# Rescheduled start-up and main loop of the raw-Bass groupnorm attention kernel: filler matmuls on the tensor engine, the K projection's two halves split, DMAs moved between queues

A Trainium2 kernel in raw Bass, reviewed for correctness before it was run.

## The reference

~~~python
import numpy as np
import jax
import jax.numpy as jnp
def _softmax(x, axis=-1):
    return jax.nn.softmax(x, axis=axis)
def _gelu(x):
    return jax.nn.gelu(x, approximate=True)
def _silu(x):
    return jax.nn.silu(x)
def _sigmoid(x):
    return jax.nn.sigmoid(x)
def _layernorm(x, axis=-1, eps=1e-05):
    m = jnp.mean(x, axis=axis, keepdims=True)
    v = jnp.var(x, axis=axis, keepdims=True)
    return (x - m) / jnp.sqrt(v + eps)
def _scatter_add(tgt, idx, src, axis=0):
    return tgt.at[idx].add(src)
def _segment_sum(src, seg, n):
    return jax.ops.segment_sum(src, seg, n)
kernel_name = 'mk_conv_seq_d1_conv_nchw256_r4_e1305b'
def setup_inputs(seed: int=0):
    np.random.seed(seed)
    _w = jnp.asarray
    def _rec_inputs():
        import jax
        import jax.numpy as jnp
        _gk = jax.random.key(seed)
        x = -0.0002928 + 1 * jax.random.normal(jax.random.fold_in(_gk, 1), (4, 64, 16, 16), jnp.float32)
        return x
    x = _rec_inputs()
    def _L0_conv_setup():
        import jax, jax.numpy as jnp
        import numpy as np
        NUM_HEADS = 4
        NUM_GROUPS = 8
        EPS = 1e-05
        key = jax.random.key(seed)
        ks = jax.random.split(key, 4)
        B, C, H, W = (4, 64, 16, 16)
        x = jax.random.normal(ks[0], (B, C, H, W), dtype=jnp.float32)
        gn_w = jnp.ones((C,), dtype=jnp.float32)
        gn_b = jnp.zeros((C,), dtype=jnp.float32)
        w_qkv = jax.random.normal(ks[1], (3 * C, C), dtype=jnp.float32) * (1.0 / np.sqrt(C))
        b_qkv = jnp.zeros((3 * C,), dtype=jnp.float32)
        w_proj = jax.random.normal(ks[2], (C, C), dtype=jnp.float32) * (1.0 / np.sqrt(C))
        b_proj = jnp.zeros((C,), dtype=jnp.float32)
        return {'x': x, 'gn_w': gn_w, 'gn_b': gn_b, 'w_qkv': w_qkv, 'b_qkv': b_qkv, 'w_proj': w_proj, 'b_proj': b_proj}
    _L0_conv_all = _L0_conv_setup()
    _L0_conv_in = {k: v for k, v in _L0_conv_all.items() if k in ('gn_w', 'gn_b', 'w_qkv', 'b_qkv', 'w_proj', 'b_proj')}
    del _L0_conv_all
    return {'x': x, 'L0_conv_gn_w': _L0_conv_in['gn_w'], 'L0_conv_gn_b': _L0_conv_in['gn_b'], 'L0_conv_w_qkv': _L0_conv_in['w_qkv'], 'L0_conv_b_qkv': _L0_conv_in['b_qkv'], 'L0_conv_w_proj': _L0_conv_in['w_proj'], 'L0_conv_b_proj': _L0_conv_in['b_proj']}
def reference(x, L0_conv_gn_w, L0_conv_gn_b, L0_conv_w_qkv, L0_conv_b_qkv, L0_conv_w_proj, L0_conv_b_proj):
    import jax
    import jax.numpy as jnp
    def _L0_conv_ref(x, gn_w, gn_b, w_qkv, b_qkv, w_proj, b_proj):
        import jax, jax.numpy as jnp
        import numpy as np
        NUM_HEADS = 4
        NUM_GROUPS = 8
        EPS = 1e-05
        B, C, H, W = x.shape
        N = H * W
        nh = NUM_HEADS
        dh = C // nh
        xg = x.reshape(B, NUM_GROUPS, C // NUM_GROUPS, N)
        mu = jnp.mean(xg, axis=(2, 3), keepdims=True)
        var = jnp.var(xg, axis=(2, 3), keepdims=True)
        h = ((xg - mu) * jax.lax.rsqrt(var + EPS)).reshape(B, C, N)
        h = h * gn_w[None, :, None] + gn_b[None, :, None]
        qkv = jnp.einsum('oc,bcn->bon', w_qkv, h) + b_qkv[None, :, None]
        q, k, v = jnp.split(qkv, 3, axis=1)
        q = q.reshape(B, nh, dh, N)
        k = k.reshape(B, nh, dh, N)
        v = v.reshape(B, nh, dh, N)
        scores = jnp.einsum('bhdi,bhdj->bhij', q, k) / jnp.sqrt(jnp.array(dh, dtype=x.dtype))
        attn = jax.nn.softmax(scores, axis=-1)
        out = jnp.einsum('bhij,bhdj->bhdi', attn, v).reshape(B, C, N)
        out = jnp.einsum('oc,bcn->bon', w_proj, out) + b_proj[None, :, None]
        return x + out.reshape(B, C, H, W)
    def _gn(v, G=32, eps=1e-05):
        B_, C_, H_, W_ = v.shape
        g = v.reshape(B_, G, C_ // G, H_, W_)
        m = jnp.mean(g, axis=(2, 3, 4), keepdims=True)
        s = jnp.var(g, axis=(2, 3, 4), keepdims=True)
        return ((g - m) / jnp.sqrt(s + eps)).reshape(v.shape)
    def _ln_c(v, eps=1e-06):
        m = jnp.mean(v, axis=1, keepdims=True)
        s = jnp.var(v, axis=1, keepdims=True)
        return (v - m) / jnp.sqrt(s + eps)
    def _ln_t(v, eps=1e-05):
        m = jnp.mean(v, axis=-1, keepdims=True)
        s = jnp.var(v, axis=-1, keepdims=True)
        return (v - m) / jnp.sqrt(s + eps)
    def _to_tokens(v):
        B_, C_, H_, W_ = v.shape
        return v.reshape(B_, C_, H_ * W_).transpose(0, 2, 1)
    def _from_tokens(t, like):
        B_, C_, H_, W_ = like.shape
        return t.transpose(0, 2, 1).reshape(B_, C_, H_, W_)
    x = _L0_conv_ref(x, L0_conv_gn_w, L0_conv_gn_b, L0_conv_w_qkv, L0_conv_b_qkv, L0_conv_w_proj, L0_conv_b_proj)
    return x
_drawn_inputs = setup_inputs
def setup_inputs(seed=0):
    import zlib
    import numpy as np
    out = dict(_drawn_inputs(seed))
    spreads = {'L0_conv_gn_w': (1.0, 0.2),
     'L0_conv_gn_b': (0.0, 0.1),
     'L0_conv_b_qkv': (0.0, 0.1),
     'L0_conv_b_proj': (0.0, 0.1)}
    factors = {}
    for name, (base, spread) in spreads.items():
        noise = np.random.default_rng([zlib.crc32(name.encode()), seed]).standard_normal(out[name].shape)
        drawn = base * np.exp(spread * noise) if base else spread * noise
        out[name] = jnp.asarray(drawn.astype(out[name].dtype))
    for name, factor in factors.items():
        out[name] = (out[name] * factor).astype(out[name].dtype)
    return out
~~~

## The kernel before

This version passed the check below.

~~~python
from contextlib import ExitStack
import concourse.bass as bass
from concourse import mybir
ALU = mybir.AluOpType
ACT = mybir.ActivationFunctionType
AX_X = mybir.AxisListType.X
F32 = mybir.dt.float32
F16 = mybir.dt.float16
def groupnorm_attention(
    nc: bass.Bass,
    x: bass.AP,
    gn_w: bass.AP,
    gn_b: bass.AP,
    w_qkv: bass.AP,
    b_qkv: bass.AP,
    w_proj: bass.AP,
    b_proj: bass.AP,
    out: bass.AP,
):
    P = 128
    B, C, HH, WW = x.shape
    N = HH * WW
    NH = 4
    D = C // NH
    GROUPS = 8
    GC = C // GROUPS
    EPS = 1e-5
    SCALE = 1.0 / float(D) ** 0.5
    T = B // 2
    NT = N // P
    Q = P // NH
    MS = 64.0
    RS = 2
    RT = 2
    RP = 8
    assert C * 2 == P and D * 2 == Q and N == 2 * P and B == 4
    x_v = x.rearrange("(t p) c h w -> (p c) t (h w)", p=2)
    out_v = out.rearrange("(t p) c h w -> (p c) t (h w)", p=2)
    WR = 3 * C // 2
    with ExitStack() as ctx:
        def sb(name, shape, dt):
            return ctx.enter_context(nc.sbuf_tensor(name, shape, dt))
        def psum(name, cols):
            return ctx.enter_context(nc.psum_tensor(name, [P, cols], F32))
        def sem(name):
            return ctx.enter_context(nc.semaphore(name))
        x_sb = sb("x_sb", [P, T, N], F32)
        w_rows = sb("w_rows", [WR, 2, C], F32)
        wp_rows = sb("wp_rows", [C, C], F32)
        gn_rows = sb("gn_rows", [2, 2, C], F32)
        bh_rows = sb("bh_rows", [2, NH, 2, D], F32)
        bc_rows = sb("bc_rows", [2, 2, C], F32)
        ident = sb("ident", [P, P], F32)
        ident16 = sb("ident16", [P, P], F16)
        minus16 = sb("minus16", [P, P], F16)
        group_avg = sb("group_avg", [P, P], F32)
        minus_half = sb("minus_half", [P, T], F32)
        half_cols = sb("half_cols", [P, 3], F32)
        gn_c = sb("gn_c", [P, 2], F32)
        b_h = sb("b_h", [P, 2], F32)
        b_c = sb("b_c", [P, 2], F32)
        kb = sb("kb", [P, 2], F32)
        w16 = sb("w16", [P, 2, 5 * C], F16)
        wp_t = sb("wp_t", [C, C], F32)
        bn = sb("bn", [P, T, 6], F32)
        st = sb("st", [P, 3, T], F32)
        gst = sb("gst", [P, 3, T], F32)
        msq = sb("msq", [P, T], F32)
        ex = sb("ex", [P, T], F32)
        ve = sb("ve", [P, T], F32)
        rstd = sb("rstd", [P, T], F32)
        ga = sb("ga", [P, T], F32)
        mga = sb("mga", [P, T], F32)
        gb = sb("gb", [P, T], F32)
        hn = sb("hn", [P, T, N], F32)
        h16 = sb("h16", [P, B, N], F16)
        q_hi = sb("q_hi", [P, B, N], F16)
        q_lom = sb("q_lom", [P, B, N], F16)
        k_hi2 = sb("k_hi2", [P, 2, N], F16)
        k_all = sb("k_all", [P, B, 2, N], F16)
        k_head = sb("k_head", [P, B, NH, 2, N], F16)
        v_sb = sb("v_sb", [P, B, NT, NH, Q], F32)
        mx = sb("mx", [P, B, NT, NH], F32)
        m_cols = sb("m_cols", [P, 2, NT, P], F16)
        probs = sb("probs", [P, RP, NT * N], F32)
        o_sb = sb("o_sb", [P, B, N], F32)
        rden = sb("rden", [P, B, NT * NH], F32)
        o_n = sb("o_n", [P, B, NT * NH, D], F32)
        ont_sb = sb("ont_sb", [C, B, N], F32)
        y_sb = sb("y_sb", [P, T, N], F32)
        ps_s = psum("ps_s", RS * 512)
        ps_t = psum("ps_t", RT * 512)
        ps_q = [psum(f"ps_q{i}", 512) for i in range(2)]
        ps_k = psum("ps_k", 512)
        ps_o = psum("ps_o", 512)
        x_in = [sem(f"x_in{t}") for t in range(T)]
        wqkv_in = sem("wqkv_in")
        wproj_in = sem("wproj_in")
        gn_in = sem("gn_in")
        bh_in = sem("bh_in")
        bc_in = sem("bc_in")
        ident_set = sem("ident_set")
        const_set = sem("const_set")
        pool_chain = sem("pool_chain")
        zeros_set = sem("zeros_set")
        mz_set = sem("mz_set")
        ones_set = sem("ones_set")
        bh_set = sem("bh_set")
        dve_chain = sem("dve_chain")
        wt_done = sem("wt_done")
        gnt_done = sem("gnt_done")
        bt_done = sem("bt_done")
        wpt_done = sem("wpt_done")
        gnc_set = sem("gnc_set")
        bc_set = sem("bc_set")
        wp_set = sem("wp_set")
        const16_set = sem("const16_set")
        whi_set = sem("whi_set")
        w16_set = sem("w16_set")
        st_set = sem("st_set")
        gst_done = sem("gst_done")
        ve_set = sem("ve_set")
        rstd_set = sem("rstd_set")
        hn_set = sem("hn_set")
        gb_set = sem("gb_set")
        hhi_set = sem("hhi_set")
        h16_set = sem("h16_set")
        q_done = sem("q_done")
        k_done = sem("k_done")
        qhi_set = sem("qhi_set")
        k2_set = sem("k2_set")
        k1_set = sem("k1_set")
        khead_set = sem("khead_set")
        v_done = sem("v_done")
        v_set = sem("v_set")
        kd_set = [sem(f"kd_set{b}") for b in range(1, B)]
        s_done = sem("s_done")
        max_done = sem("max_done")
        mcols_set = sem("mcols_set")
        m_done = sem("m_done")
        qlom_set = sem("qlom_set")
        t_done = sem("t_done")
        exp_done = sem("exp_done")
        pv_done = sem("pv_done")
        o_set = sem("o_set")
        ot_done = sem("ot_done")
        on_set = sem("on_set")
        ont_done = sem("ont_done")
        ont_set = sem("ont_set")
        y_done = sem("y_done")
        fin_set = sem("fin_set")
        out_done = sem("out_done")
        def half(b):
            return slice((b % 2) * C, (b % 2) * C + C)
        def quad(h):
            return slice(h * Q, h * Q + Q)
        wt_qk = ps_t[:, 0:2 * C].rearrange("p (g d) -> p g d", d=D).unsqueeze(2).to_broadcast([P, 2 * NH, 2, D])
        wt_v = ps_t[:, 2 * C:3 * C]
        def w_part(part, v):
            if v:
                return w16[:, part, 4 * C:5 * C]
            return w16[:, part, 0:4 * C].rearrange("p (g r d) -> p g r d", r=2, d=D)
        block = ctx.enter_context(nc.Block())
        @block.sync
        def _(sp):
            sp.dma_start(x_sb[:, 0, :], x_v[:, 0, :]).then_inc(x_in[0], 16)
            sp.dma_start(x_sb[:, 1, :], x_v[:, 1, :]).then_inc(x_in[1], 16)
            sp.dma_start(w_rows[:], w_qkv.rearrange("(t p) c -> p t c", t=2)).then_inc(wqkv_in, 16)
            for i in range(2):
                src = b_qkv[i * C:i * C + C].rearrange("(a h d) -> a h d", a=1, h=NH)
                sp.dma_start(bh_rows[i:i + 1], src.unsqueeze(2).to_broadcast([1, NH, 2, D])).then_inc(bh_in, 16)
            sp.dma_start(wp_rows[:], w_proj).then_inc(wproj_in, 16)
            for i, src in enumerate((b_qkv[2 * C:3 * C], b_proj)):
                sp.dma_start(bc_rows[i:i + 1], src.rearrange("(a c) -> a c", a=1).unsqueeze(1).to_broadcast([1, 2, C])
                             ).then_inc(bc_in, 16)
            for b in range(1, B):
                sp.wait_ge(k1_set, b + 1)
                sp.wait_ge(k2_set, b + 1)
                sp.wait_ge(zeros_set, b)
                for h in range(NH):
                    sp.dma_start(k_head[quad(h), b, h, :, :], k_all[quad(h), b, :, :]).then_inc(kd_set[b - 1], 16)
            for t in range(T):
                sp.wait_ge(fin_set, 2 * t + 2)
                sp.dma_start(out_v[:, t, :], y_sb[:, t, :]).then_inc(out_done, 16)
            sp.wait_ge(out_done, 16 * T)
        @block.gpsimd
        def _(pool):
            n = [0]
            def link(ins):
                n[0] += 1
                ins.then_inc(pool_chain, 1)
                pool.wait_ge(pool_chain, n[0])
            for i, src in enumerate((gn_w, gn_b)):
                pool.dma_start(gn_rows[i:i + 1], src.rearrange("(a c) -> a c", a=1).unsqueeze(1).to_broadcast([1, 2, C])
                               ).then_inc(gn_in, 16)
            link(nc.gpsimd.memset(ident[:], 0.0))
            nc.gpsimd.affine_select(out=ident[:], in_=ident[:], compare_op=ALU.not_equal, fill=1.0, base=0,
                                    pattern=[[-1, P]], channel_multiplier=1).then_inc(ident_set, 1)
            link(nc.gpsimd.memset(group_avg[:], 1.0 / GC))
            ga_v = group_avg[:].rearrange("p (g c) -> p g c", c=GC)
            link(nc.gpsimd.affine_select(out=ga_v, in_=ga_v, compare_op=ALU.is_ge, fill=0.0, base=0,
                                         pattern=[[-GC, P // GC], [0, GC]], channel_multiplier=1))
            link(nc.gpsimd.affine_select(out=ga_v, in_=ga_v, compare_op=ALU.is_ge, fill=0.0, base=GC - 1,
                                         pattern=[[GC, P // GC], [0, GC]], channel_multiplier=-1))
            nc.gpsimd.memset(minus_half[:], -0.5).then_inc(const_set, 1)
            pool.wait_ge(ve_set, 1)
            nc.gpsimd.tensor_tensor(rstd[:], ve[:], minus_half[:], ALU.pow).then_inc(rstd_set, 1)
            nc.gpsimd.memset(m_cols[:].rearrange("p a t n -> p (a t n)").bitcast(F32), 0.0).then_inc(mz_set, 1)
            nc.gpsimd.memset(v_sb[:].rearrange("p b t h e -> p (b t h) e")[:, :, D:Q], 1.0).then_inc(ones_set, 1)
            for b in range(1, B):
                nc.gpsimd.memset(k_head[:, b].rearrange("p h b n -> p (h b n)").bitcast(F32), 0.0).then_inc(zeros_set, 1)
        @block.tensor
        def _(pe):
            def scores(b, h):
                u = b * NH + h
                if b == 0:
                    pe.wait_ge(khead_set, u + 1)
                elif h == 0:
                    pe.wait_ge(kd_set[b - 1], 16 * NH)
                pe.wait_ge(qhi_set, b + 1)
                if u >= RS:
                    pe.wait_ge(max_done, u - RS + 1)
                for qt in range(NT):
                    r = (u % RS) * 512 + qt * N
                    mm = nc.tensor.matmul(ps_s[:, r:r + N], q_hi[:, b, qt * P:qt * P + P], k_head[:, b, h, 0, :],
                                          start=True, stop=True)
                mm.then_inc(s_done, 1)
            def scores_t(b, h):
                u = b * NH + h
                if h == 0:
                    pe.wait_ge(qlom_set, b + 1)
                if u < RT:
                    pe.wait_ge(bc_set, 1)
                if u >= RT:
                    pe.wait_ge(exp_done, u - RT + 1)
                for kt in range(NT):
                    r = (u % RT) * 512 + kt * N
                    ks = slice(kt * P, kt * P + P)
                    nc.tensor.matmul(ps_t[:, r:r + N], k_head[:, b, h, 0, ks], q_hi[:, b, :],
                                     start=True, stop=False)
                    mm = nc.tensor.matmul(ps_t[:, r:r + N], k_head[:, b, h, 1, ks], q_lom[:, b, :],
                                          start=False, stop=True)
                mm.then_inc(t_done, 1)
            def q_proj(b):
                pe.wait_ge(h16_set, b + 1)
                if b >= 2:
                    pe.wait_ge(qlom_set, b - 1)
                for part in range(2):
                    mm = nc.tensor.matmul(ps_q[b % 2][:, 0:N], w16[:, part, 0:P], h16[:, b, :],
                                          start=(part == 0), stop=(part == 1))
                mm.then_inc(q_done, 1)
            def k_proj(b):
                pe.wait_ge(h16_set, b + 1)
                if b >= 1:
                    pe.wait_ge(k1_set, b)
                for part in range(2):
                    mm = nc.tensor.matmul(ps_k[:, 0:N], w16[:, part, P:2 * P], h16[:, b, :],
                                          start=(part == 0), stop=(part == 1))
                mm.then_inc(k_done, 1)
            def v_proj(b):
                pe.wait_ge(h16_set, b + 1)
                for kt in range(NT):
                    for part in range(2):
                        r = (b * NT + kt) * C
                        mm = nc.tensor.matmul(ps_o[:, r:r + C], h16[:, b, kt * P:kt * P + P], w16[:, part, 2 * P:2 * P + C],
                                              start=(part == 0), stop=(part == 1))
                if b == B - 1:
                    mm.then_inc(v_done, 1)
            def low_and_max(b):
                ps = ps_q[b % 2]
                nc.tensor.matmul(ps[:, 0:N], minus16[:], q_hi[:, b, :], start=False, stop=True, skip_group_check=True)
                pe.wait_ge(mcols_set, b + 1)
                for qt in range(NT):
                    mm = nc.tensor.matmul(ps[:, qt * P:qt * P + P], m_cols[:, b % 2, qt, :], ident16[:],
                                          start=False, stop=True, skip_group_check=True)
                mm.then_inc(m_done, 1)
            def weighted_values(b):
                if b == 0:
                    pe.wait_ge(v_set, 1)
                    pe.wait_ge(ones_set, 1)
                if b >= 1:
                    pe.wait_ge(fin_set, b)
                pe.wait_ge(exp_done, (b + 1) * NH)
                for kt in range(NT):
                    for h in range(NH):
                        mm = nc.tensor.matmul(ps_o[quad(h), 0:N], v_sb[:, b, kt, h, :],
                                              probs[:, (b * NH + h) % RP, kt * N:kt * N + N],
                                              start=(kt == 0), stop=(kt == NT - 1), skip_group_check=True)
                mm.then_inc(pv_done, 1)
            def turn_out(b):
                pe.wait_ge(o_set, b + 1)
                for qt in range(NT):
                    mm = nc.tensor.transpose(ps_o[:, qt * P:qt * P + P], o_sb[:, b, qt * P:qt * P + P], ident[:])
                mm.then_inc(ot_done, 1)
            def turn_back(b):
                pe.wait_ge(on_set, b + 1)
                for qt in range(NT):
                    mm = nc.tensor.transpose(ps_o[0:C, N + qt * P:N + qt * P + P],
                                             o_n[:, b, qt * NH:qt * NH + NH, :].rearrange("p h d -> p (h d)"), ident[:])
                mm.then_inc(ont_done, 1)
            def project(b):
                pe.wait_ge(ont_set, b + 1)
                nc.tensor.matmul(ps_o[half(b), 0:N], wp_t[:], ont_sb[:, b, :], start=True, stop=True).then_inc(y_done, 1)
            pe.wait_ge(ident_set, 1)
            pe.wait_ge(wqkv_in, 16)
            for p in range(2):
                for t in range(2):
                    mm = nc.tensor.matmul(ps_t[half(p), t * WR:t * WR + WR], w_rows[:, t, :], ident[0:WR, 0:WR],
                                          start=True, stop=True)
            mm.then_inc(wt_done, 1)
            pe.wait_ge(const_set, 1)
            pe.wait_ge(st_set, 1)
            nc.tensor.matmul(ps_o[:, 0:3 * T], group_avg[:], st[:].rearrange("p a t -> p (a t)"),
                             start=True, stop=True).then_inc(gst_done, 1)
            pe.wait_ge(gn_in, 32)
            nc.tensor.transpose(ps_k[:, 0:2], gn_rows[:].rearrange("p a c -> p (a c)"), ident[0:2, 0:2]
                                ).then_inc(gnt_done, 1)
            pe.wait_ge(bh_in, 32)
            nc.tensor.transpose(ps_s[:, 0:2], bh_rows[:].rearrange("p h r d -> p (h r d)"), ident[0:2, 0:2]
                                ).then_inc(bt_done, 1)
            pe.wait_ge(w16_set, 1)
            pe.wait_ge(gnc_set, 1)
            q_proj(0)
            k_proj(0)
            pe.wait_ge(wproj_in, 16)
            pe.wait_ge(bc_in, 32)
            nc.tensor.transpose(ps_t[0:C, 512:512 + C], wp_rows[:], ident[0:C, 0:C])
            nc.tensor.transpose(ps_t[:, 512 + C:512 + C + 2], bc_rows[:].rearrange("p a c -> p (a c)"),
                                ident[0:2, 0:2]).then_inc(wpt_done, 1)
            k_proj(1)
            for s in range(B + 2):
                for h in range(NH):
                    if s < B:
                        scores(s, h)
                    if 1 <= s <= B:
                        scores_t(s - 1, h)
                    if h == 0 and s + 1 < B:
                        q_proj(s + 1)
                    if h == 1 and s + 2 < B:
                        k_proj(s + 2)
                    if s >= 2 and h < 3:
                        (turn_out, turn_back, project)[h](s - 2)
                if s == 0:
                    for b in range(B):
                        v_proj(b)
                if s < B:
                    low_and_max(s)
                if 1 <= s <= B:
                    weighted_values(s - 1)
        @block.vector
        def _(dve):
            n = [0]
            def link(ins):
                n[0] += 1
                ins.then_inc(dve_chain, 1)
                dve.wait_ge(dve_chain, n[0])
            def h_low(b):
                dve.wait_ge(hn_set, b // 2 + 1)
                dve.wait_ge(hhi_set, b + 1)
                nc.vector.tensor_tensor(h16[half(b + 1), b, :], hn[half(b), b // 2, :], h16[half(b), b, :],
                                        ALU.subtract).then_inc(h16_set, 1)
            def k_low(b):
                dve.wait_ge(k2_set, b + 1)
                nc.vector.scalar_tensor_tensor(out=k_all[:, b, 0, :], in0=ps_k[:, 0:N], scalar=b_h[:, 1:2],
                                               in1=k_hi2[:, b % 2, :], op0=ALU.add, op1=ALU.subtract).then_inc(k1_set, 1)
            def row_max(b, h):
                u = b * NH + h
                dve.wait_ge(s_done, u + 1)
                r = (u % RS) * 512
                nc.vector.tensor_reduce(mx[:, b, :, h], ps_s[:, r:r + NT * N].rearrange("p (t n) -> p t n", n=N),
                                        AX_X, ALU.max).then_inc(max_done, 1)
            def max_cols(b):
                dve.wait_ge(max_done, (b + 1) * NH)
                if b == 0:
                    dve.wait_ge(mz_set, 1)
                if b >= 2:
                    dve.wait_ge(m_done, b - 1)
                cols = m_cols[:, b % 2, :, :].rearrange("p t (h e) -> p t h e", e=Q)[:, :, :, D]
                nc.vector.tensor_scalar(cols, mx[:, b, :, :], 1.0 / MS, None, ALU.mult).then_inc(mcols_set, 1)
            def normalise(b):
                dve.wait_ge(ot_done, b + 1)
                ot = ps_o[:, 0:N].rearrange("p (g e) -> p g e", e=Q)
                link(nc.vector.reciprocal(rden[:, b, :], ot[:, :, D]))
                nc.vector.tensor_tensor(o_n[:, b, :, :], ot[:, :, 0:D],
                                        rden[:, b, :].unsqueeze(2).to_broadcast([P, NT * NH, D]),
                                        ALU.mult).then_inc(on_set, 1)
            def residual(b):
                dve.wait_ge(y_done, b + 1)
                nc.vector.scalar_tensor_tensor(out=y_sb[half(b), b // 2, :], in0=ps_o[half(b), 0:N],
                                               scalar=b_c[half(b), 1:2], in1=x_sb[half(b), b // 2, :],
                                               op0=ALU.add, op1=ALU.add).then_inc(fin_set, 1)
            nc.vector.memset(k_head[:, 0].rearrange("p h b n -> p (h b n)").bitcast(F32), 0.0)
            for t in range(T):
                dve.wait_ge(x_in[t], 16)
                link(nc.vector.bn_stats(bn[:, t, :], x_sb[:, t, :]))
            nc.vector.bn_aggr(st[:, 0:2, 0], bn[:, 0, :])
            link(nc.vector.bn_aggr(st[:, 0:2, 1], bn[:, 1, :]))
            nc.vector.tensor_tensor(st[:, 2, :], st[:, 0, :], st[:, 0, :], ALU.mult).then_inc(st_set, 1)
            dve.wait_ge(gst_done, 1)
            link(nc.vector.tensor_copy(gst[:].rearrange("p a t -> p (a t)"), ps_o[:, 0:3 * T]))
            nc.vector.tensor_tensor(ex[:], gst[:, 1, :], gst[:, 2, :], ALU.add)
            link(nc.vector.tensor_tensor(msq[:], gst[:, 0, :], gst[:, 0, :], ALU.mult))
            nc.vector.scalar_tensor_tensor(out=ve[:], in0=ex[:], scalar=EPS, in1=msq[:],
                                           op0=ALU.add, op1=ALU.subtract).then_inc(ve_set, 1)
            dve.wait_ge(gnt_done, 1)
            nc.vector.tensor_copy(gn_c[:], ps_k[:, 0:2]).then_inc(gnc_set, 1)
            nc.vector.tensor_copy(ident16[:], ident[:])
            nc.vector.tensor_scalar(minus16[:], ident[:], -1.0, None, ALU.mult).then_inc(const16_set, 1)
            dve.wait_ge(rstd_set, 1)
            dve.wait_ge(gnc_set, 1)
            link(nc.vector.tensor_scalar(ga[:], rstd[:], gn_c[:, 0:1], None, ALU.mult))
            link(nc.vector.tensor_tensor(mga[:], gst[:, 0, :], ga[:], ALU.mult))
            nc.vector.tensor_scalar(gb[:], mga[:], gn_c[:, 1:2], -1.0, ALU.subtract, ALU.mult).then_inc(gb_set, 1)
            dve.wait_ge(gb_set, 1)
            for t in range(T):
                nc.vector.tensor_scalar(hn[:, t, :], x_sb[:, t, :], ga[:, t:t + 1], gb[:, t:t + 1],
                                        ALU.mult, ALU.add).then_inc(hn_set, 1)
            h_low(0)
            h_low(1)
            dve.wait_ge(whi_set, 1)
            nc.vector.tensor_tensor(w_part(1, 0), wt_qk, w_part(0, 0), ALU.subtract)
            nc.vector.tensor_tensor(w_part(1, 1), wt_v, w_part(0, 1), ALU.subtract).then_inc(w16_set, 1)
            iq = ident[:].rearrange("p (h r d) -> p h r d", r=2, d=D)
            nc.vector.tensor_reduce(half_cols[:, 0:1], iq[:, :, 0, :], mybir.AxisListType.XY, ALU.add)
            nc.vector.tensor_reduce(half_cols[:, 1:2], iq[:, :, 1, :], mybir.AxisListType.XY, ALU.add)
            nc.vector.tensor_reduce(half_cols[:, 2:3], iq[:, :, 1, 0], AX_X, ALU.add)
            dve.wait_ge(bt_done, 1)
            link(nc.vector.tensor_copy(b_h[:], ps_s[:, 0:2]))
            nc.vector.tensor_tensor(kb[:, 0:1], b_h[:, 1:2], half_cols[:, 1:2], ALU.mult)
            link(nc.vector.tensor_tensor(kb[:, 1:2], b_h[:, 1:2], half_cols[:, 0:1], ALU.mult))
            nc.vector.scalar_tensor_tensor(out=kb[:, 1:2], in0=half_cols[:, 2:3], scalar=-MS, in1=kb[:, 1:2],
                                           op0=ALU.mult, op1=ALU.add).then_inc(bh_set, 1)
            k_low(0)
            dve.wait_ge(k1_set, 1)
            for h in range(NH):
                nc.vector.tensor_copy(k_head[quad(h), 0, h, :, :], k_all[quad(h), 0, :, :]).then_inc(khead_set, 1)
            h_low(2)
            h_low(3)
            k_low(1)
            dve.wait_ge(wpt_done, 1)
            nc.vector.tensor_copy(wp_t[:], ps_t[0:C, 512:512 + C])
            nc.vector.tensor_copy(b_c[:], ps_t[:, 512 + C:512 + C + 2]).then_inc(bc_set, 1)
            for s in range(B + 2):
                for h in range(NH):
                    if s < B:
                        row_max(s, h)
                    if h == 1 and s + 2 < B:
                        k_low(s + 2)
                    if s >= 2 and h in (0, 2):
                        (normalise, None, residual)[h](s - 2)
                if s < B:
                    max_cols(s)
                if s == 0:
                    dve.wait_ge(v_done, 1)
                    nc.vector.tensor_copy(v_sb[:].rearrange("p b t h e -> p (b t h) e")[:, :, 0:D],
                                          ps_o[:, :].rearrange("p (g d) -> p g d", d=D)).then_inc(v_set, 1)
        @block.scalar
        def _(act):
            def h_high(b):
                act.wait_ge(gb_set, 1)
                t = b // 2
                nc.scalar.activation(h16[half(b), b, :], x_sb[half(b), t, :], ACT.Identity, bias=gb[half(b), t:t + 1],
                                     scale=ga[half(b), t:t + 1]).then_inc(hhi_set, 1)
            def q_high(b):
                act.wait_ge(q_done, b + 1)
                nc.scalar.activation(q_hi[:, b, :], ps_q[b % 2][:, 0:N], ACT.Identity, bias=b_h[:, 0:1]).then_inc(qhi_set, 1)
            def k_high(b):
                act.wait_ge(k_done, b + 1)
                if b >= 2:
                    act.wait_ge(k1_set, b - 1)
                nc.scalar.activation(k_hi2[:, b % 2, :], ps_k[:, 0:N], ACT.Identity, bias=kb[:, 0:1],
                                     scale=half_cols[:, 1:2])
                nc.scalar.activation(k_all[:, b, 1, :], ps_k[:, 0:N], ACT.Identity, bias=kb[:, 1:2],
                                     scale=half_cols[:, 0:1]).then_inc(k2_set, 1)
            def soft_exp(b, h):
                u = b * NH + h
                act.wait_ge(t_done, u + 1)
                if u >= RP:
                    act.wait_ge(pv_done, (u - RP) // NH + 1)
                r = (u % RT) * 512
                nc.scalar.activation(probs[:, u % RP, :], ps_t[:, r:r + NT * N], ACT.Exp, scale=SCALE
                                     ).then_inc(exp_done, 1)
            def q_low_max(b):
                act.wait_ge(m_done, b + 1)
                nc.scalar.activation(q_lom[:, b, :], ps_q[b % 2][:, 0:N], ACT.Identity, bias=b_h[:, 0:1]
                                     ).then_inc(qlom_set, 1)
            def save_out(b):
                act.wait_ge(pv_done, b + 1)
                nc.scalar.activation(o_sb[:, b, :], ps_o[:, 0:N], ACT.Copy).then_inc(o_set, 1)
            def save_turned(b):
                act.wait_ge(ont_done, b + 1)
                nc.scalar.activation(ont_sb[:, b, :], ps_o[0:C, N:2 * N], ACT.Identity, bias=b_c[0:C, 0:1]
                                     ).then_inc(ont_set, 1)
            act.wait_ge(wt_done, 1)
            nc.scalar.activation(w_part(0, 0), wt_qk, ACT.Copy)
            nc.scalar.activation(w_part(0, 1), wt_v, ACT.Copy).then_inc(whi_set, 1)
            for b in range(B):
                h_high(b)
            act.wait_ge(bh_set, 1)
            q_high(0)
            k_high(0)
            k_high(1)
            for s in range(B + 2):
                for h in range(NH):
                    if 1 <= s <= B:
                        soft_exp(s - 1, h)
                    if h == 0 and s + 1 < B:
                        q_high(s + 1)
                    if h == 1 and s + 2 < B:
                        k_high(s + 2)
                    if h == 1 and s >= 2:
                        save_turned(s - 2)
                if s < B:
                    q_low_max(s)
                if 1 <= s <= B:
                    save_out(s - 1)
_INS = ['x', 'L0_conv_gn_w', 'L0_conv_gn_b', 'L0_conv_w_qkv', 'L0_conv_b_qkv', 'L0_conv_w_proj', 'L0_conv_b_proj']
_OUTS = [((4, 64, 16, 16), 'float32')]
def kernel(**inputs):
    import numpy as _np
    import concourse.bacc as _bacc
    from concourse import mybir as _mybir
    from concourse.bass_utils import run_bass_kernel_spmd as _run
    nc = _bacc.Bacc("TRN2", target_bir_lowering=False, num_devices=1)
    arrays, args = {}, []
    for name in _INS:
        a = _np.ascontiguousarray(inputs[name])
        arrays[f"in_{name}_dram"] = a
        args.append(nc.dram_tensor(f"in_{name}_dram", a.shape, _mybir.dt.from_np(a.dtype), kind="ExternalInput").ap())
    for i, (shape, dtype) in enumerate(_OUTS):
        dt = _mybir.dt.from_np(_np.dtype(dtype))
        args.append(nc.dram_tensor(f"out_{i}_dram", shape, dt, kind="ExternalOutput").ap())
    groupnorm_attention(nc, *args)
    r = _run(nc, [arrays], core_ids=[0])
    got = tuple(r.results[0][f"out_{i}_dram"] for i in range(len(_OUTS)))
    return got[0]
~~~

## The change

The change shortens the start-up and removes gaps on the tensor engine. Zero-valued filler matmuls keep that engine's clock up. Constants are built while the inputs load, the K projection's high and low parts get separate signals so the first scores can start earlier, and only half of batch 0's K is copied per head before scoring begins. The loop over batches is written out as an explicit interleave of scores, transposed scores, weighted values and output steps, with the vector and scalar queues ordered to match.

~~~diff
--- before.py
+++ after.py
@@ -32,8 +32,9 @@
     MS = 64.0
     RS = 2
     RT = 2
     RP = 8
+    WARM = (4, 2, 6)
     assert C * 2 == P and D * 2 == Q and N == 2 * P and B == 4
     x_v = x.rearrange("(t p) c h w -> (p c) t (h w)", p=2)
     out_v = out.rearrange("(t p) c h w -> (p c) t (h w)", p=2)
     WR = 3 * C // 2
@@ -50,8 +51,9 @@
         gn_rows = sb("gn_rows", [2, 2, C], F32)
         bh_rows = sb("bh_rows", [2, NH, 2, D], F32)
         bc_rows = sb("bc_rows", [2, 2, C], F32)
         ident = sb("ident", [P, P], F32)
+        zeros = sb("zeros", [P, 512], F16)
         ident16 = sb("ident16", [P, P], F16)
         minus16 = sb("minus16", [P, P], F16)
         group_avg = sb("group_avg", [P, P], F32)
         minus_half = sb("minus_half", [P, T], F32)
@@ -105,8 +107,14 @@
         zeros_set = sem("zeros_set")
         mz_set = sem("mz_set")
         ones_set = sem("ones_set")
         bh_set = sem("bh_set")
+        bias_set = sem("bias_set")
+        bn_set = sem("bn_set")
+        half_set = sem("half_set")
+        zt_set = sem("zt_set")
+        k0z_set = sem("k0z_set")
+        khi_set = sem("khi_set")
         dve_chain = sem("dve_chain")
         wt_done = sem("wt_done")
         gnt_done = sem("gnt_done")
         bt_done = sem("bt_done")
@@ -165,11 +173,11 @@
         def _(sp):
             sp.dma_start(x_sb[:, 0, :], x_v[:, 0, :]).then_inc(x_in[0], 16)
             sp.dma_start(x_sb[:, 1, :], x_v[:, 1, :]).then_inc(x_in[1], 16)
             sp.dma_start(w_rows[:], w_qkv.rearrange("(t p) c -> p t c", t=2)).then_inc(wqkv_in, 16)
-            for i in range(2):
-                src = b_qkv[i * C:i * C + C].rearrange("(a h d) -> a h d", a=1, h=NH)
-                sp.dma_start(bh_rows[i:i + 1], src.unsqueeze(2).to_broadcast([1, NH, 2, D])).then_inc(bh_in, 16)
+            for i, src in enumerate((gn_w, gn_b)):
+                sp.dma_start(gn_rows[i:i + 1], src.rearrange("(a c) -> a c", a=1).unsqueeze(1).to_broadcast([1, 2, C])
+                             ).then_inc(gn_in, 16)
             sp.dma_start(wp_rows[:], w_proj).then_inc(wproj_in, 16)
             for i, src in enumerate((b_qkv[2 * C:3 * C], b_proj)):
                 sp.dma_start(bc_rows[i:i + 1], src.rearrange("(a c) -> a c", a=1).unsqueeze(1).to_broadcast([1, 2, C])
                              ).then_inc(bc_in, 16)
@@ -189,11 +197,8 @@
             def link(ins):
                 n[0] += 1
                 ins.then_inc(pool_chain, 1)
                 pool.wait_ge(pool_chain, n[0])
-            for i, src in enumerate((gn_w, gn_b)):
-                pool.dma_start(gn_rows[i:i + 1], src.rearrange("(a c) -> a c", a=1).unsqueeze(1).to_broadcast([1, 2, C])
-                               ).then_inc(gn_in, 16)
             link(nc.gpsimd.memset(ident[:], 0.0))
             nc.gpsimd.affine_select(out=ident[:], in_=ident[:], compare_op=ALU.not_equal, fill=1.0, base=0,
                                     pattern=[[-1, P]], channel_multiplier=1).then_inc(ident_set, 1)
             link(nc.gpsimd.memset(group_avg[:], 1.0 / GC))
@@ -202,8 +207,11 @@
                                          pattern=[[-GC, P // GC], [0, GC]], channel_multiplier=1))
             link(nc.gpsimd.affine_select(out=ga_v, in_=ga_v, compare_op=ALU.is_ge, fill=0.0, base=GC - 1,
                                          pattern=[[GC, P // GC], [0, GC]], channel_multiplier=-1))
             nc.gpsimd.memset(minus_half[:], -0.5).then_inc(const_set, 1)
+            for i in range(2):
+                src = b_qkv[i * C:i * C + C].rearrange("(a h d) -> a h d", a=1, h=NH)
+                pool.dma_start(bh_rows[i:i + 1], src.unsqueeze(2).to_broadcast([1, NH, 2, D])).then_inc(bh_in, 16)
             pool.wait_ge(ve_set, 1)
             nc.gpsimd.tensor_tensor(rstd[:], ve[:], minus_half[:], ALU.pow).then_inc(rstd_set, 1)
             nc.gpsimd.memset(m_cols[:].rearrange("p a t n -> p (a t n)").bitcast(F32), 0.0).then_inc(mz_set, 1)
             nc.gpsimd.memset(v_sb[:].rearrange("p b t h e -> p (b t h) e")[:, :, D:Q], 1.0).then_inc(ones_set, 1)
@@ -226,8 +234,10 @@
                                           start=True, stop=True)
                 mm.then_inc(s_done, 1)
             def scores_t(b, h):
                 u = b * NH + h
+                if b == 0:
+                    pe.wait_ge(khead_set, NH + h + 1)
                 if h == 0:
                     pe.wait_ge(qlom_set, b + 1)
                 if u < RT:
                     pe.wait_ge(bc_set, 1)
@@ -252,8 +262,9 @@
             def k_proj(b):
                 pe.wait_ge(h16_set, b + 1)
                 if b >= 1:
                     pe.wait_ge(k1_set, b)
+                    pe.wait_ge(k2_set, b)
                 for part in range(2):
                     mm = nc.tensor.matmul(ps_k[:, 0:N], w16[:, part, P:2 * P], h16[:, b, :],
                                           start=(part == 0), stop=(part == 1))
                 mm.then_inc(k_done, 1)
@@ -300,8 +311,11 @@
                 mm.then_inc(ont_done, 1)
             def project(b):
                 pe.wait_ge(ont_set, b + 1)
                 nc.tensor.matmul(ps_o[half(b), 0:N], wp_t[:], ont_sb[:, b, :], start=True, stop=True).then_inc(y_done, 1)
+            def keep_busy(products):
+                for _ in range(products):
+                    nc.tensor.matmul(ps_s[:, 512:1024], zeros[:, 0:P], zeros[:], start=True, stop=True)
             pe.wait_ge(ident_set, 1)
             pe.wait_ge(wqkv_in, 16)
             for p in range(2):
                 for t in range(2):
@@ -314,40 +328,66 @@
                              start=True, stop=True).then_inc(gst_done, 1)
             pe.wait_ge(gn_in, 32)
             nc.tensor.transpose(ps_k[:, 0:2], gn_rows[:].rearrange("p a c -> p (a c)"), ident[0:2, 0:2]
                                 ).then_inc(gnt_done, 1)
+            pe.wait_ge(zt_set, 1)
+            keep_busy(WARM[0])
             pe.wait_ge(bh_in, 32)
             nc.tensor.transpose(ps_s[:, 0:2], bh_rows[:].rearrange("p h r d -> p (h r d)"), ident[0:2, 0:2]
                                 ).then_inc(bt_done, 1)
             pe.wait_ge(w16_set, 1)
             pe.wait_ge(gnc_set, 1)
+            k_proj(0)
             q_proj(0)
-            k_proj(0)
+            keep_busy(WARM[1])
             pe.wait_ge(wproj_in, 16)
             pe.wait_ge(bc_in, 32)
             nc.tensor.transpose(ps_t[0:C, 512:512 + C], wp_rows[:], ident[0:C, 0:C])
             nc.tensor.transpose(ps_t[:, 512 + C:512 + C + 2], bc_rows[:].rearrange("p a c -> p (a c)"),
                                 ident[0:2, 0:2]).then_inc(wpt_done, 1)
+            q_proj(1)
+            keep_busy(WARM[2])
+            scores(0, 0)
             k_proj(1)
-            for s in range(B + 2):
-                for h in range(NH):
-                    if s < B:
-                        scores(s, h)
-                    if 1 <= s <= B:
-                        scores_t(s - 1, h)
-                    if h == 0 and s + 1 < B:
-                        q_proj(s + 1)
-                    if h == 1 and s + 2 < B:
-                        k_proj(s + 2)
-                    if s >= 2 and h < 3:
-                        (turn_out, turn_back, project)[h](s - 2)
-                if s == 0:
-                    for b in range(B):
-                        v_proj(b)
+            scores(0, 1)
+            v_proj(0)
+            v_proj(1)
+            scores(0, 2)
+            scores(0, 3)
+            v_proj(2)
+            v_proj(3)
+            k_proj(2)
+            low_and_max(0)
+            for s in range(1, B + 2):
+                if s < B:
+                    scores(s, 0)
+                    scores(s, 1)
+                if s >= 2:
+                    weighted_values(s - 2)
+                if s <= B:
+                    scores_t(s - 1, 0)
+                if s < B:
+                    scores(s, 2)
+                if s + 1 < B:
+                    q_proj(s + 1)
+                if s <= B:
+                    scores_t(s - 1, 1)
+                if s < B:
+                    scores(s, 3)
+                if s >= 2:
+                    turn_out(s - 2)
+                if s <= B:
+                    scores_t(s - 1, 2)
+                if s + 2 < B:
+                    k_proj(s + 2)
+                if s >= 2:
+                    turn_back(s - 2)
                 if s < B:
                     low_and_max(s)
-                if 1 <= s <= B:
-                    weighted_values(s - 1)
+                if s <= B:
+                    scores_t(s - 1, 3)
+                if s >= 2:
+                    project(s - 2)
         @block.vector
         def _(dve):
             n = [0]
             def link(ins):
@@ -359,9 +399,9 @@
                 dve.wait_ge(hhi_set, b + 1)
                 nc.vector.tensor_tensor(h16[half(b + 1), b, :], hn[half(b), b // 2, :], h16[half(b), b, :],
                                         ALU.subtract).then_inc(h16_set, 1)
             def k_low(b):
-                dve.wait_ge(k2_set, b + 1)
+                dve.wait_ge(khi_set, b + 1)
                 nc.vector.scalar_tensor_tensor(out=k_all[:, b, 0, :], in0=ps_k[:, 0:N], scalar=b_h[:, 1:2],
                                                in1=k_hi2[:, b % 2, :], op0=ALU.add, op1=ALU.subtract).then_inc(k1_set, 1)
             def row_max(b, h):
                 u = b * NH + h
@@ -388,12 +428,21 @@
                 dve.wait_ge(y_done, b + 1)
                 nc.vector.scalar_tensor_tensor(out=y_sb[half(b), b // 2, :], in0=ps_o[half(b), 0:N],
                                                scalar=b_c[half(b), 1:2], in1=x_sb[half(b), b // 2, :],
                                                op0=ALU.add, op1=ALU.add).then_inc(fin_set, 1)
-            nc.vector.memset(k_head[:, 0].rearrange("p h b n -> p (h b n)").bitcast(F32), 0.0)
+            nc.vector.memset(zeros[:].bitcast(F32), 0.0).then_inc(zt_set, 1)
+            nc.vector.memset(k_head[:, 0].rearrange("p h b n -> p (h b n)").bitcast(F32), 0.0).then_inc(k0z_set, 1)
+            dve.wait_ge(ident_set, 1)
+            nc.vector.tensor_copy(ident16[:], ident[:])
+            nc.vector.tensor_scalar(minus16[:], ident[:], -1.0, None, ALU.mult).then_inc(const16_set, 1)
+            iq = ident[:].rearrange("p (h r d) -> p h r d", r=2, d=D)
+            nc.vector.tensor_reduce(half_cols[:, 0:1], iq[:, :, 0, :], mybir.AxisListType.XY, ALU.add)
+            nc.vector.tensor_reduce(half_cols[:, 1:2], iq[:, :, 1, :], mybir.AxisListType.XY, ALU.add)
+            nc.vector.tensor_reduce(half_cols[:, 2:3], iq[:, :, 1, 0], AX_X, ALU.add).then_inc(half_set, 1)
             for t in range(T):
                 dve.wait_ge(x_in[t], 16)
-                link(nc.vector.bn_stats(bn[:, t, :], x_sb[:, t, :]))
+                nc.vector.bn_stats(bn[:, t, :], x_sb[:, t, :]).then_inc(bn_set, 1)
+            dve.wait_ge(bn_set, T)
             nc.vector.bn_aggr(st[:, 0:2, 0], bn[:, 0, :])
             link(nc.vector.bn_aggr(st[:, 0:2, 1], bn[:, 1, :]))
             nc.vector.tensor_tensor(st[:, 2, :], st[:, 0, :], st[:, 0, :], ALU.mult).then_inc(st_set, 1)
             dve.wait_ge(gst_done, 1)
@@ -401,60 +450,71 @@
             nc.vector.tensor_tensor(ex[:], gst[:, 1, :], gst[:, 2, :], ALU.add)
             link(nc.vector.tensor_tensor(msq[:], gst[:, 0, :], gst[:, 0, :], ALU.mult))
             nc.vector.scalar_tensor_tensor(out=ve[:], in0=ex[:], scalar=EPS, in1=msq[:],
                                            op0=ALU.add, op1=ALU.subtract).then_inc(ve_set, 1)
+            dve.wait_ge(whi_set, 1)
+            nc.vector.tensor_tensor(w_part(1, 0), wt_qk, w_part(0, 0), ALU.subtract)
+            nc.vector.tensor_tensor(w_part(1, 1), wt_v, w_part(0, 1), ALU.subtract).then_inc(w16_set, 1)
             dve.wait_ge(gnt_done, 1)
             nc.vector.tensor_copy(gn_c[:], ps_k[:, 0:2]).then_inc(gnc_set, 1)
-            nc.vector.tensor_copy(ident16[:], ident[:])
-            nc.vector.tensor_scalar(minus16[:], ident[:], -1.0, None, ALU.mult).then_inc(const16_set, 1)
             dve.wait_ge(rstd_set, 1)
             dve.wait_ge(gnc_set, 1)
             link(nc.vector.tensor_scalar(ga[:], rstd[:], gn_c[:, 0:1], None, ALU.mult))
             link(nc.vector.tensor_tensor(mga[:], gst[:, 0, :], ga[:], ALU.mult))
             nc.vector.tensor_scalar(gb[:], mga[:], gn_c[:, 1:2], -1.0, ALU.subtract, ALU.mult).then_inc(gb_set, 1)
             dve.wait_ge(gb_set, 1)
-            for t in range(T):
-                nc.vector.tensor_scalar(hn[:, t, :], x_sb[:, t, :], ga[:, t:t + 1], gb[:, t:t + 1],
-                                        ALU.mult, ALU.add).then_inc(hn_set, 1)
+            nc.vector.tensor_scalar(hn[:, 0, :], x_sb[:, 0, :], ga[:, 0:1], gb[:, 0:1], ALU.mult, ALU.add
+                                    ).then_inc(hn_set, 1)
+            dve.wait_ge(bt_done, 1)
+            dve.wait_ge(half_set, 1)
+            nc.vector.tensor_copy(b_h[:], ps_s[:, 0:2]).then_inc(bias_set, 1)
             h_low(0)
+            dve.wait_ge(bias_set, 1)
+            nc.vector.tensor_tensor(kb[:, 0:1], b_h[:, 1:2], half_cols[:, 1:2], ALU.mult).then_inc(bh_set, 1)
+            nc.vector.tensor_tensor(kb[:, 1:2], b_h[:, 1:2], half_cols[:, 0:1], ALU.mult).then_inc(bias_set, 1)
             h_low(1)
-            dve.wait_ge(whi_set, 1)
-            nc.vector.tensor_tensor(w_part(1, 0), wt_qk, w_part(0, 0), ALU.subtract)
-            nc.vector.tensor_tensor(w_part(1, 1), wt_v, w_part(0, 1), ALU.subtract).then_inc(w16_set, 1)
-            iq = ident[:].rearrange("p (h r d) -> p h r d", r=2, d=D)
-            nc.vector.tensor_reduce(half_cols[:, 0:1], iq[:, :, 0, :], mybir.AxisListType.XY, ALU.add)
-            nc.vector.tensor_reduce(half_cols[:, 1:2], iq[:, :, 1, :], mybir.AxisListType.XY, ALU.add)
-            nc.vector.tensor_reduce(half_cols[:, 2:3], iq[:, :, 1, 0], AX_X, ALU.add)
-            dve.wait_ge(bt_done, 1)
-            link(nc.vector.tensor_copy(b_h[:], ps_s[:, 0:2]))
-            nc.vector.tensor_tensor(kb[:, 0:1], b_h[:, 1:2], half_cols[:, 1:2], ALU.mult)
-            link(nc.vector.tensor_tensor(kb[:, 1:2], b_h[:, 1:2], half_cols[:, 0:1], ALU.mult))
+            dve.wait_ge(bias_set, 2)
             nc.vector.scalar_tensor_tensor(out=kb[:, 1:2], in0=half_cols[:, 2:3], scalar=-MS, in1=kb[:, 1:2],
                                            op0=ALU.mult, op1=ALU.add).then_inc(bh_set, 1)
             k_low(0)
             dve.wait_ge(k1_set, 1)
+            dve.wait_ge(k0z_set, 1)
             for h in range(NH):
-                nc.vector.tensor_copy(k_head[quad(h), 0, h, :, :], k_all[quad(h), 0, :, :]).then_inc(khead_set, 1)
+                nc.vector.tensor_copy(k_head[quad(h), 0, h, 0, :], k_all[quad(h), 0, 0, :]).then_inc(khead_set, 1)
+            nc.vector.tensor_scalar(hn[:, 1, :], x_sb[:, 1, :], ga[:, 1:2], gb[:, 1:2], ALU.mult, ALU.add
+                                    ).then_inc(hn_set, 1)
+            row_max(0, 0)
+            k_low(1)
+            row_max(0, 1)
+            dve.wait_ge(k2_set, 1)
+            for h in range(NH):
+                nc.vector.tensor_copy(k_head[quad(h), 0, h, 1, :], k_all[quad(h), 0, 1, :]).then_inc(khead_set, 1)
+            row_max(0, 2)
             h_low(2)
             h_low(3)
-            k_low(1)
+            row_max(0, 3)
+            max_cols(0)
+            dve.wait_ge(v_done, 1)
+            nc.vector.tensor_copy(v_sb[:].rearrange("p b t h e -> p (b t h) e")[:, :, 0:D],
+                                  ps_o[:, :].rearrange("p (g d) -> p g d", d=D)).then_inc(v_set, 1)
+            k_low(2)
             dve.wait_ge(wpt_done, 1)
             nc.vector.tensor_copy(wp_t[:], ps_t[0:C, 512:512 + C])
             nc.vector.tensor_copy(b_c[:], ps_t[:, 512 + C:512 + C + 2]).then_inc(bc_set, 1)
-            for s in range(B + 2):
-                for h in range(NH):
-                    if s < B:
-                        row_max(s, h)
-                    if h == 1 and s + 2 < B:
-                        k_low(s + 2)
-                    if s >= 2 and h in (0, 2):
-                        (normalise, None, residual)[h](s - 2)
+            for s in range(1, B + 2):
                 if s < B:
+                    row_max(s, 0)
+                    row_max(s, 1)
+                    row_max(s, 2)
+                if s >= 2:
+                    normalise(s - 2)
+                if s < B:
+                    row_max(s, 3)
                     max_cols(s)
-                if s == 0:
-                    dve.wait_ge(v_done, 1)
-                    nc.vector.tensor_copy(v_sb[:].rearrange("p b t h e -> p (b t h) e")[:, :, 0:D],
-                                          ps_o[:, :].rearrange("p (g d) -> p g d", d=D)).then_inc(v_set, 1)
+                if s + 2 < B:
+                    k_low(s + 2)
+                if s >= 2:
+                    residual(s - 2)
         @block.scalar
         def _(act):
             def h_high(b):
                 act.wait_ge(gb_set, 1)
@@ -465,12 +525,19 @@
                 act.wait_ge(q_done, b + 1)
                 nc.scalar.activation(q_hi[:, b, :], ps_q[b % 2][:, 0:N], ACT.Identity, bias=b_h[:, 0:1]).then_inc(qhi_set, 1)
             def k_high(b):
                 act.wait_ge(k_done, b + 1)
+                if b == 0:
+                    act.wait_ge(half_set, 1)
+                    act.wait_ge(bh_set, 1)
                 if b >= 2:
                     act.wait_ge(k1_set, b - 1)
                 nc.scalar.activation(k_hi2[:, b % 2, :], ps_k[:, 0:N], ACT.Identity, bias=kb[:, 0:1],
-                                     scale=half_cols[:, 1:2])
+                                     scale=half_cols[:, 1:2]).then_inc(khi_set, 1)
+            def k_second(b):
+                if b == 0:
+                    act.wait_ge(bh_set, 2)
+                act.wait_ge(k1_set, b + 1)
                 nc.scalar.activation(k_all[:, b, 1, :], ps_k[:, 0:N], ACT.Identity, bias=kb[:, 1:2],
                                      scale=half_cols[:, 0:1]).then_inc(k2_set, 1)
             def soft_exp(b, h):
                 u = b * NH + h
@@ -493,28 +560,41 @@
                                      ).then_inc(ont_set, 1)
             act.wait_ge(wt_done, 1)
             nc.scalar.activation(w_part(0, 0), wt_qk, ACT.Copy)
             nc.scalar.activation(w_part(0, 1), wt_v, ACT.Copy).then_inc(whi_set, 1)
-            for b in range(B):
-                h_high(b)
-            act.wait_ge(bh_set, 1)
+            h_high(0)
+            h_high(1)
+            k_high(0)
             q_high(0)
-            k_high(0)
+            k_second(0)
+            h_high(2)
+            h_high(3)
             k_high(1)
-            for s in range(B + 2):
-                for h in range(NH):
-                    if 1 <= s <= B:
-                        soft_exp(s - 1, h)
-                    if h == 0 and s + 1 < B:
-                        q_high(s + 1)
-                    if h == 1 and s + 2 < B:
-                        k_high(s + 2)
-                    if h == 1 and s >= 2:
-                        save_turned(s - 2)
+            k_second(1)
+            q_high(1)
+            k_high(2)
+            k_second(2)
+            q_low_max(0)
+            for s in range(1, B + 2):
+                if s >= 2:
+                    save_out(s - 2)
+                if s <= B:
+                    soft_exp(s - 1, 0)
+                if s + 1 < B:
+                    q_high(s + 1)
+                if s <= B:
+                    soft_exp(s - 1, 1)
+                if s + 2 < B:
+                    k_high(s + 2)
+                    k_second(s + 2)
+                if s <= B:
+                    soft_exp(s - 1, 2)
+                if s >= 2:
+                    save_turned(s - 2)
                 if s < B:
                     q_low_max(s)
-                if 1 <= s <= B:
-                    save_out(s - 1)
+                if s <= B:
+                    soft_exp(s - 1, 3)
 _INS = ['x', 'L0_conv_gn_w', 'L0_conv_gn_b', 'L0_conv_w_qkv', 'L0_conv_b_qkv', 'L0_conv_w_proj', 'L0_conv_b_proj']
 _OUTS = [((4, 64, 16, 16), 'float32')]
 def kernel(**inputs):
     import numpy as _np
~~~

## The check

The check is the build for the chip, then a run in the instruction-level simulator with its race detector on. The run must end, and the outputs must be finite and agree with the reference within bounds. The ways it can end:

A. it passes
B. a data race: two accesses to the same memory (SBUF, PSUM or DRAM) that nothing orders, a PSUM bank conflict among them
C. a semaphore race: a wait that different increments can meet, or an increment or clear that is not ordered with a wait and can change what the wait sees
D. deadlock or hang: instructions wait on each other for ever, whether the build finds the cycle, the simulator stops, or the run times out
E. NaN or inf turns up in an output or on the way
F. wrong values: finite, but they differ from the reference by more than the check allows
G. a read of memory that was never written or still holds another tile's data, or an access out of bounds
H. the build refuses the kernel: no space, an operand or instruction that the hardware rules do not allow, or a check of the builder such as low-precision accumulation
I. the chip stops the program with an error

## The review, before the run

**`ps_k` (one bank; PE, ACT and DVE all use it).** This is the riskiest edit, because the two ACT reads no longer both precede the DVE read.
- The order is now `k_high` → `khi_set` → `k_low` (`dve.wait_ge(khi_set, b + 1)`) → `k1_set` → `k_second` (`act.wait_ge(k1_set, b + 1)`) → `k2_set`. ACT and DVE never read the bank together.
- The next `k_proj` waits for both `k1_set >= b` and the new `k2_set >= b`. `k_proj(0)` waits on `gnc_set`, which covers the `gn_c` copy.
- `k_hi2` has two slots. `k_high(2)` waits `k1_set >= 1`, and ACT has already waited for 2 by then.

**`kb`, `b_h`, `half_cols`.**
- `bias_set` reaches 1 after `b_h` and 2 after the first write of `kb[:, 1:2]`. DVE waits on each value before the dependent read.
- `bh_set` is 1 once `kb[:, 0:1]` is final and 2 once `kb[:, 1:2]` is final. `k_high(0)` needs 1 and `k_second(0)` needs 2.
- While ACT reads column 0, DVE may write column 1. The bytes are disjoint.
- `half_set` guards `half_cols` on both engines.

**`k_head` for batch 0.** `khead_set` counts 1–4 for part 0 and 5–8 for part 1. `scores(0,h)` waits `h+1` and `scores_t(0,h)` waits `NH + h + 1`. The zero fill is covered by `k0z_set`. Part 1 is copied only after `k2_set >= 1`. For b ≥ 1, SP waits on `k1_set`, `k2_set` and `zeros_set`, and PE waits for 64.

**`ps_s` and the filler.** `keep_busy` writes only columns 512:1024, the second bank. DVE's `b_h` copy reads 0:2 in the first bank. All fillers precede `scores(0,0)` in PE order, and `zt_set` guards `zeros`. `scores(0,0)` overwrites columns 0:2 after `khead_set >= 1`, which follows the `b_h` copy. Later units wait `max_done >= u-1`.

**`ps_q`.** No other `start=True` lands in a bank between `q_proj(b)` and `low_and_max(b)`, so the accumulation bits survive. `q_proj(2)` and `q_proj(3)` wait `qlom_set` 1 and 2. PE has passed `qhi_set >= b+1` before accumulating.

**`ps_t`.** Bank 0 is free after `w16_set`, bank 1 after `bc_set`, then `exp_done >= u-1`.

**`ps_o`.** The chain is the statistics copy, `v_proj` (after `h16_set`), the `v_sb` copy (`v_set`), then per batch pv → o → ot → on → ont → y → fin. `weighted_values(b)` waits `fin_set >= b`. The move to trip `b+2` keeps each link.

**Deadlock, start-up.**
- PE's `k_proj(1)` needs `k2_set` 1. ACT gives it after `k_low(0)`, which precedes DVE's `row_max(0,0)`.
- `v_proj(2)` needs `h_low(2)`, which sits behind `row_max(0,2)`. `scores(0,2)` is already issued by then.
- `k_low(2)` follows the `v_done` wait, and PE issues `v_proj(3)` before `k_proj(2)`.

**Deadlock, loop.**
- Trip 1: `k_low(3)` follows `max_cols(1)`, needing `s_done` 8. PE reaches `scores(1,3)` before `k_proj(3)`.
- Trip 2: `normalise(0)` comes before `row_max(2,3)`. PE issues `scores(2,3)`, needing only `max_done` 10, and then `turn_out(0)`. `low_and_max(2)` needs `max_cols(2)`, which follows.
- ACT puts `save_turned` and `q_low_max` before the last exponential. PE matches with `turn_back`, `low_and_max`, `scores_t(·,3)`.
- Trips 4 and 5 drain with `exp_done` 12 and 16.

**Other items found safe.**
- `probs` reuse needs `pv_done` 1 for u = 8–11 and 2 for u = 12–15.
- `m_cols` slots are guarded by `m_done`.
- `hn_set` is 1 for `h_low(0)` and `h_low(1)`, and 2 for `h_low(2)` and `h_low(3)`.
- `bn_set` is waited at `T` before `bn_aggr`.
- `gn_in` and `bh_in` are each waited at their full 32 after changing queues.
- Every added semaphore has one incrementing engine. `zeros` adds 1 KiB per partition.
- The arithmetic is unchanged apart from adding nothing but discarded zero products.

Least trust: the `khi_set`/`k1_set`/`k2_set` handover on `ps_k`, which closes on paper.

Chances: A 0.90, B 0.04, C 0.01, D 0.02, E 0.005, F 0.01, G 0.005, H 0.01, I 0.

Forecast: A

## The result

The version passed the check.

## An earlier try

An earlier version of this change deadlocked:

~~~text
DeadlockException: Deadlock detected!
simulate(): machine quiescent with 22 timeline(s) still parked — deadlock:
  core 0 I-176: parked on DeviceAcquire { device: Engine { engine: PE, component: WAIT_STAGE }, role: OTHER, parts: DeviceParts { mask: 65535, mode: 0 } }
  core 0 I-176: parked on SemWait { wait: SyncWait { sync_type: semaphore, id: 138, ant_name: Some("h16_set"), wait_mode: sem_ge_imm, wait_value: Some(3), wait_reg: None }, receive_overhead_ns: 29 }
  core 0 I-177: parked on DeviceAcquire { device: Engine { engine: PE, component: WAIT_STAGE }, role: OTHER, parts: DeviceParts { mask: 65535, mode: 0 } }
  core 0 I-178: parked on DeviceAcquire { device: Engine { engine: PE, component: WAIT_STAGE }, role: OTHER, parts: DeviceParts { mask: 65535, mode: 0 } }
  core 0 I-179: parked on DeviceAcquire { device: Engine { engine: PE, component: WAIT_STAGE }, role: OTHER, parts: DeviceParts { mask: 65535, mode: 0 } }
  core 0 I-181: parked on DeviceAcquire { device: Engine { engine: PE, component: WAIT_STAGE }, role: OTHER, parts: DeviceParts { mask: 65535, mode: 0 } }
[cut]
~~~

From that version to this one:

~~~diff
--- before.py
+++ after.py
@@ -349,10 +349,12 @@
             scores(0, 0)
             k_proj(1)
             scores(0, 1)
-            for b in range(B):
-                v_proj(b)
+            v_proj(0)
+            v_proj(1)
             scores(0, 2)
             scores(0, 3)
+            v_proj(2)
+            v_proj(3)
             k_proj(2)
             low_and_max(0)
             for s in range(1, B + 2):
~~~

## Which parts matter

Each of these was run through the same check:

- the change without its part at lines 169 to 230 (from `for i in range(2):`) of the kernel before: passed the check
- the change without its part at lines 323 to 395 (from `q_proj(0)`) of the kernel before: deadlocked ("DeadlockException: Deadlock detected! / simulate(): machine quiescent with 15 timeline(s) still parked — deadlock: /   core 0 I-123: parked on DeviceAcquire { device: Engine { engine: PE, component: WAIT_STAGE }, role: OTHER, parts: DeviceParts { mask: 65535, mode: 0 } }")
- the change without its part at lines 405 to 439 (from `dve.wait_ge(gnt_done, 1)`) of the kernel before: read memory that it had not written, or went out of bounds ("RuntimeError: Attempt to read data for sbuf tensor k_all (id: 40) accessed memory that's partially uninitialized")

## Why

**Queue order at start-up, decided by the earlier try.** That version differs from this one only in the tensor queue. It ran `scores(0, 0)`, `k_proj(1)`, `scores(0, 1)`, then `v_proj` for all four batches, and only then `scores(0, 2)`.

- On the vector queue, `row_max(0, 2)` stands before `h_low(2)`.
- `row_max(0, 2)` waits for `s_done` 3, which `scores(0, 2)` gives.
- `v_proj(2)` runs `pe.wait_ge(h16_set, b + 1)`, a wait for 3, and that third increment comes from `h_low(2)`.

So PE stood at `v_proj(2)` ahead of `scores(0, 2)`, while the vector queue stood at `row_max(0, 2)` ahead of `h_low(2)`. Each waited for the other.

The report shows the PE side: `h16_set` with `wait_value: Some(3)`. `q_proj(2)` and `k_proj(2)` wait for the same value, but `v_proj(2)` is the first of the three on that queue. The vector side is cut from the printed text and is read from the code.

The fix puts `scores(0, 2)` and `scores(0, 3)` before `v_proj(2)`. Nothing on the vector queue changed.

**The split of K for batch 0, supported by a run.** `k_all[:, 0, 1, :]` is now written by `k_second(0)`, which itself waits for `k1_set` 1. The old copy took both halves, `k_all[quad(h), 0, :, :]`, after `k1_set` 1 alone.

With lines 405 to 439 left out, that old copy comes back and the run stops on `k_all`: "partially uninitialized". That range also removes one of the two `bh_set` increments, so the kept `act.wait_ge(bh_set, 2)` would hold `k_second(0)` for ever there. The run therefore does not test the copy's order by itself; that the old copy does not wait for `k_second(0)` is read from the code. In the passing version the first copy takes part 0 only. The second is behind `dve.wait_ge(k2_set, 1)`.

**The bank `ps_k`.** The order is `khi_set`, then `k_low`, then `k1_set`, then `k_second`, then `k2_set`. `k_proj` now has `pe.wait_ge(k2_set, b)`, because `k1_set` no longer covers the last read.

- Without that wait, `k_proj(1)` could overwrite the bank under `k_second(0)` (not run).
- Keeping the old `k2_set` wait in `k_low` would make a cycle with `act.wait_ge(k1_set, b + 1)` (not run alone).

**A wait that is not load-bearing.** By the hunk header `@@ -226,8 +234,10 @@`, the new `pe.wait_ge(khead_set, NH + h + 1)` falls between old lines 229 and 230. It is therefore in the left-out part 169 to 230, which passed.

The order survives another way. `scores_t(0, 0)` waits for `qlom_set` 1, which needs `m_done` 1, then `mcols_set` 1, then `max_done` 4. Two of those maxima follow the part 1 copies on the vector queue. The same run shows that the exchange of DMA queues carries no correctness.

**What the evidence does not settle.** Leaving out lines 323 to 395 deadlocked, but that range also removes the memset that increments `zt_set`. It removes the increment of `half_set` and the switch of `k_low` to `khi_set` as well.

The kept `pe.wait_ge(zt_set, 1)` alone stops PE before `k_proj(0)`. So that run does not test the rewritten tensor order by itself. The main loop's order and the `ps_o` chain are shown only by the two passes, the full one and the one without lines 169 to 230.

## On a chip

No run on a chip is shown. Whether the filler matmuls help rests on the Trainium skill's TensorE page ("TensorE: Matmul & The Clock Gate"), which ties the array clock to activity over a free-running window of about 3.4 µs; the check measured no speed.

## The review in hindsight

The forecast was right. The step that decided it was tracing the start-up across two queues: "`v_proj(2)` needs `h_low(2)`, which sits behind `row_max(0,2)`. `scores(0,2)` is already issued by then." That is the very pair on which the earlier try deadlocked, and the review closed it by position on both queues.

Its account of batch 0's K fits the evidence, though the run also lacked a `bh_set` increment. It said part 1 "is copied only after `k2_set >= 1`", and the run with lines 405 to 439 left out failed on a read of `k_all`.

One real weakness is the ranking. The review gave least trust to the `khi_set`/`k1_set`/`k2_set` handover on `ps_k`. The only shown failure of the change as a whole came from queue order at start-up, which the review listed without marking it as fragile.

A smaller omission is `minus16` and `ident16`. PE never waits on `const16_set`, and the review does not say what orders them before `low_and_max(0)`. The code does order them: both are written on the vector queue ahead of the instruction that gives `w16_set`, and PE waits for that.

## What to carry to other kernels

When a schedule is rewritten on several in-order queues, write the queues side by side and, for each wait, find the increment's place on the other queue and what stands in front of it. Placing `v_proj(2)` ahead of `scores(0, 2)` was enough to deadlock the earlier try. When one producer is split into two signals, recheck every consumer that relied on the old signal to cover both halves, copies of the whole buffer included. A run with a large part left out can fail on a missing increment, so check what else the range removes before reading it as a test of the order.
